# Second SAGE layer in `node_sage`: PSUM layout of the output product, its matmuls, and the two engines that evacuate it

A Trainium2 kernel in raw Bass, reviewed for correctness before it was run.

## The reference

~~~python
import numpy as np
import jax
import jax.numpy as jnp
def _softmax(x, axis=-1):
    return jax.nn.softmax(x, axis=axis)
def _gelu(x):
    return jax.nn.gelu(x, approximate=True)
def _silu(x):
    return jax.nn.silu(x)
def _sigmoid(x):
    return jax.nn.sigmoid(x)
def _layernorm(x, axis=-1, eps=1e-05):
    m = jnp.mean(x, axis=axis, keepdims=True)
    v = jnp.var(x, axis=axis, keepdims=True)
    return (x - m) / jnp.sqrt(v + eps)
def _scatter_add(tgt, idx, src, axis=0):
    return tgt.at[idx].add(src)
def _segment_sum(src, seg, n):
    return jax.ops.segment_sum(src, seg, n)
kernel_name = 'mk_gnn_preln_d4_gnn_r32_38ebb2'
def setup_inputs(seed: int=0):
    np.random.seed(seed)
    _w = jnp.asarray
    def _rec_inputs():
        import jax
        import jax.numpy as jnp
        _gk = jax.random.key(seed)
        x = -0.0003713 + 1 * jax.random.normal(jax.random.fold_in(_gk, 1), (50000, 128), jnp.float32)
        src = jax.random.randint(jax.random.fold_in(_gk, 2), (50000,), 0, 50000, jnp.int32)
        dst = jax.random.randint(jax.random.fold_in(_gk, 3), (50000,), 0, 50000, jnp.int32)
        _o = jnp.argsort(dst, stable=True)
        src = src[_o]
        dst = dst[_o]
        edge_attr_128 = -5.16925e-05 + 1.00005 * jax.random.normal(jax.random.fold_in(_gk, 12), (50000, 128), jnp.float32)
        edge_attr_64 = -8.16379e-05 + 0.999858 * jax.random.normal(jax.random.fold_in(_gk, 13), (50000, 64), jnp.float32)
        edge_weight = jax.random.uniform(jax.random.fold_in(_gk, 15), (50000,), jnp.float32, 0.0, 1)
        return (x, src, dst, edge_attr_128, edge_attr_64, edge_weight)
    x, src, dst, edge_attr_128, edge_attr_64, edge_weight = _rec_inputs()
    def _L0_gnn_setup():
        import jax, jax.numpy as jnp
        import numpy as np
        N = 3125
        R = 8
        HFR = 128
        HTO = 128
        NNZ = 50000
        key = jax.random.key(seed)
        k1, k2, k3, k4, k5 = jax.random.split(key, 5)
        nodes = jax.random.normal(k1, (N, HFR), dtype=jnp.float32)
        rows = jax.random.randint(k2, (NNZ,), 0, N * R)
        cols = jax.random.randint(k3, (NNZ,), 0, N)
        indices = jnp.stack([rows, cols]).astype(jnp.int64)
        values = jax.random.uniform(k4, (NNZ,), dtype=jnp.float32)
        weights = jax.random.normal(k5, (R, HFR, HTO), dtype=jnp.float32) * np.float32(1.0 / np.sqrt(HFR))
        return {'nodes': nodes, 'indices': indices, 'values': values, 'weights': weights}
    _L0_gnn_all = _L0_gnn_setup()
    _L0_gnn_in = {k: v for k, v in _L0_gnn_all.items() if k in ('weights',)}
    del _L0_gnn_all
    def _L1_gnn_setup():
        import jax, jax.numpy as jnp
        import numpy as np
        N_NODES = 50000
        N_EDGES = 25000
        D = 128
        def _layer_norm(h, gamma, beta, eps=1e-05):
            mu = jnp.mean(h, axis=-1, keepdims=True)
            var = jnp.mean(jnp.square(h - mu), axis=-1, keepdims=True)
            return (h - mu) * jax.lax.rsqrt(var + eps) * gamma + beta
        key = jax.random.key(seed)
        ks = jax.random.split(key, 6)
        s1 = 1.0 / np.sqrt(2 * D)
        s2 = 1.0 / np.sqrt(2 * D)
        return {'x': jax.random.normal(ks[0], (N_NODES, D), dtype=jnp.float32), 'edge_index': jax.random.randint(ks[1], (2, N_EDGES), 0, N_NODES, dtype=jnp.int32), 'edge_attr': jax.random.normal(ks[2], (N_EDGES, D), dtype=jnp.float32), 'W1': jax.random.normal(ks[3], (2 * D, 2 * D), dtype=jnp.float32) * s1, 'b1': jnp.zeros((2 * D,), dtype=jnp.float32), 'W2': jax.random.normal(ks[4], (2 * D, D), dtype=jnp.float32) * s2, 'b2': jnp.zeros((D,), dtype=jnp.float32), 'ln_gamma': jnp.ones((D,), dtype=jnp.float32), 'ln_beta': jnp.zeros((D,), dtype=jnp.float32)}
    _L1_gnn_all = _L1_gnn_setup()
    _L1_gnn_in = {k: v for k, v in _L1_gnn_all.items() if k in ('W1', 'b1', 'W2', 'b2', 'ln_gamma', 'ln_beta')}
    del _L1_gnn_all
    def _L2_gnn_setup():
        import jax, jax.numpy as jnp
        import numpy as np
        N_NODES = 3125
        N_EDGES = 50000
        NDIM_IN = 128
        EDIMS = 64
        NDIM_OUT = 128
        NUM_HEADS = 4
        HEAD_DIM = NDIM_OUT // NUM_HEADS
        key = jax.random.key(seed)
        ks = jax.random.split(key, 10)
        in_dim = NDIM_IN + EDIMS
        b1 = float(np.sqrt(6.0 / (in_dim + NDIM_OUT)))
        b2 = float(np.sqrt(6.0 / (NDIM_OUT + NDIM_OUT)))
        bav = float(np.sqrt(6.0 / (NUM_HEADS + HEAD_DIM)))
        return {'nfeats': jax.random.normal(ks[0], (N_NODES, NDIM_IN), dtype=jnp.float32), 'efeats': jax.random.normal(ks[1], (N_EDGES, EDIMS), dtype=jnp.float32), 'src': jax.random.randint(ks[2], (N_EDGES,), 0, N_NODES, dtype=jnp.int32), 'dst': jax.random.randint(ks[3], (N_EDGES,), 0, N_NODES, dtype=jnp.int32), 'W_proj_w': jax.random.uniform(ks[4], (NDIM_OUT, in_dim), jnp.float32, -b1, b1), 'W_proj_b': jnp.zeros((NDIM_OUT,), jnp.float32), 'attn_vec': jax.random.uniform(ks[5], (NUM_HEADS, HEAD_DIM), jnp.float32, -bav, bav), 'W_out_w': jax.random.uniform(ks[6], (NDIM_OUT, NDIM_OUT), jnp.float32, -b2, b2), 'W_out_b': jnp.zeros((NDIM_OUT,), jnp.float32), 'ln_gamma': jnp.ones((NDIM_OUT,), jnp.float32), 'ln_beta': jnp.zeros((NDIM_OUT,), jnp.float32)}
    _L2_gnn_all = _L2_gnn_setup()
    _L2_gnn_in = {k: v for k, v in _L2_gnn_all.items() if k in ('W_proj_w', 'W_proj_b', 'attn_vec', 'W_out_w', 'W_out_b', 'ln_gamma', 'ln_beta')}
    del _L2_gnn_all
    def _L3_gnn_setup():
        import jax, jax.numpy as jnp
        import numpy as np
        N_NODES = 50000
        N_EDGES = 25000
        F_IN = 128
        HIDDEN = 256
        F_OUT = 128
        def _glorot(key, shape):
            fan_in, fan_out = shape
            lim = jnp.sqrt(6.0 / (fan_in + fan_out))
            return jax.random.uniform(key, shape, jnp.float32, -lim, lim)
        def _sage_conv(x, src, dst, W_l, b, W_r, n_nodes):
            agg = jax.ops.segment_sum(x[src], dst, num_segments=n_nodes)
            cnt = jax.ops.segment_sum(jnp.ones((src.shape[0],), x.dtype), dst, num_segments=n_nodes)
            mean = agg / jnp.maximum(cnt, 1.0)[:, None]
            return mean @ W_l + b + x @ W_r
        key = jax.random.key(seed)
        ks = jax.random.split(key, 8)
        x = jax.random.normal(ks[0], (N_NODES, F_IN), jnp.float32)
        edge_index = jax.random.randint(ks[1], (2, N_EDGES), 0, N_NODES, jnp.int64)
        return {'x': x, 'edge_index': edge_index, 'W1_l': _glorot(ks[2], (F_IN, HIDDEN)), 'b1': jnp.zeros((HIDDEN,), jnp.float32), 'W1_r': _glorot(ks[3], (F_IN, HIDDEN)), 'W2_l': _glorot(ks[4], (HIDDEN, F_OUT)), 'b2': jnp.zeros((F_OUT,), jnp.float32), 'W2_r': _glorot(ks[5], (HIDDEN, F_OUT))}
    _L3_gnn_all = _L3_gnn_setup()
    _L3_gnn_in = {k: v for k, v in _L3_gnn_all.items() if k in ('W1_l', 'b1', 'W1_r', 'W2_l', 'b2', 'W2_r')}
    del _L3_gnn_all
    return {'x': x, 'src': src, 'dst': dst, 'edge_attr_128': edge_attr_128, 'edge_attr_64': edge_attr_64, 'edge_weight': edge_weight, 'L0_gnn_weights': _L0_gnn_in['weights'], 'L1_gnn_W1': _L1_gnn_in['W1'], 'L1_gnn_b1': _L1_gnn_in['b1'], 'L1_gnn_W2': _L1_gnn_in['W2'], 'L1_gnn_b2': _L1_gnn_in['b2'], 'L1_gnn_ln_gamma': _L1_gnn_in['ln_gamma'], 'L1_gnn_ln_beta': _L1_gnn_in['ln_beta'], 'L2_gnn_W_proj_w': _L2_gnn_in['W_proj_w'], 'L2_gnn_W_proj_b': _L2_gnn_in['W_proj_b'], 'L2_gnn_attn_vec': _L2_gnn_in['attn_vec'], 'L2_gnn_W_out_w': _L2_gnn_in['W_out_w'], 'L2_gnn_W_out_b': _L2_gnn_in['W_out_b'], 'L2_gnn_ln_gamma': _L2_gnn_in['ln_gamma'], 'L2_gnn_ln_beta': _L2_gnn_in['ln_beta'], 'L3_gnn_W1_l': _L3_gnn_in['W1_l'], 'L3_gnn_b1': _L3_gnn_in['b1'], 'L3_gnn_W1_r': _L3_gnn_in['W1_r'], 'L3_gnn_W2_l': _L3_gnn_in['W2_l'], 'L3_gnn_b2': _L3_gnn_in['b2'], 'L3_gnn_W2_r': _L3_gnn_in['W2_r']}
def reference(x, src, dst, edge_attr_128, edge_attr_64, edge_weight, L0_gnn_weights, L1_gnn_W1, L1_gnn_b1, L1_gnn_W2, L1_gnn_b2, L1_gnn_ln_gamma, L1_gnn_ln_beta, L2_gnn_W_proj_w, L2_gnn_W_proj_b, L2_gnn_attn_vec, L2_gnn_W_out_w, L2_gnn_W_out_b, L2_gnn_ln_gamma, L2_gnn_ln_beta, L3_gnn_W1_l, L3_gnn_b1, L3_gnn_W1_r, L3_gnn_W2_l, L3_gnn_b2, L3_gnn_W2_r):
    import jax
    import jax.numpy as jnp
    def _L0_gnn_ref(nodes, indices, values, weights):
        import jax, jax.numpy as jnp
        import numpy as np
        N = 3125
        R = 8
        HFR = 128
        HTO = 128
        NNZ = 50000
        n = nodes.shape[0]
        r = weights.shape[0]
        rows, cols = (indices[0], indices[1])
        msgs = values[:, None] * nodes[cols]
        agg = jax.ops.segment_sum(msgs, rows, num_segments=n * r)
        agg = agg.reshape(r, n, -1)
        out = jnp.einsum('rij,rnj->ni', weights, agg)
        return jax.nn.relu(out)
    def _L1_gnn_ref(x, edge_index, edge_attr, W1, b1, W2, b2, ln_gamma, ln_beta):
        import jax, jax.numpy as jnp
        import numpy as np
        N_NODES = 50000
        N_EDGES = 25000
        D = 128
        def _layer_norm(h, gamma, beta, eps=1e-05):
            mu = jnp.mean(h, axis=-1, keepdims=True)
            var = jnp.mean(jnp.square(h - mu), axis=-1, keepdims=True)
            return (h - mu) * jax.lax.rsqrt(var + eps) * gamma + beta
        j = edge_index[1]
        agg = jax.ops.segment_sum(edge_attr, j, num_segments=x.shape[0])
        out = jnp.concatenate([x, agg], axis=-1)
        h = jax.nn.silu(out @ W1 + b1)
        h = h @ W2 + b2
        h = _layer_norm(h, ln_gamma, ln_beta)
        return x + h
    def _L2_gnn_ref(nfeats, efeats, src, dst, W_proj_w, W_proj_b, attn_vec, W_out_w, W_out_b, ln_gamma, ln_beta):
        import jax, jax.numpy as jnp
        import numpy as np
        N_NODES = 3125
        N_EDGES = 50000
        NDIM_IN = 128
        EDIMS = 64
        NDIM_OUT = 128
        NUM_HEADS = 4
        HEAD_DIM = NDIM_OUT // NUM_HEADS
        N = nfeats.shape[0]
        H, D = attn_vec.shape
        x = jnp.concatenate([nfeats[src], efeats], axis=1)
        x_proj = (x @ W_proj_w.T + W_proj_b).reshape(-1, H, D)
        e = jnp.sum(x_proj * attn_vec, axis=-1)
        emax = jax.ops.segment_max(e, dst, num_segments=N)
        ex = jnp.exp(e - emax[dst])
        denom = jax.ops.segment_sum(ex, dst, num_segments=N)
        alpha = ex / denom[dst]
        m = (x_proj * alpha[:, :, None]).reshape(-1, H * D)
        h_neigh = jax.ops.segment_sum(m, dst, num_segments=N)
        h = jax.nn.relu((h_neigh + nfeats) @ W_out_w.T + W_out_b)
        mu = jnp.mean(h, axis=-1, keepdims=True)
        var = jnp.mean((h - mu) ** 2, axis=-1, keepdims=True)
        return (h - mu) * jax.lax.rsqrt(var + 1e-05) * ln_gamma + ln_beta
    def _L3_gnn_ref(x, edge_index, W1_l, b1, W1_r, W2_l, b2, W2_r):
        import jax, jax.numpy as jnp
        import numpy as np
        N_NODES = 50000
        N_EDGES = 25000
        F_IN = 128
        HIDDEN = 256
        F_OUT = 128
        def _glorot(key, shape):
            fan_in, fan_out = shape
            lim = jnp.sqrt(6.0 / (fan_in + fan_out))
            return jax.random.uniform(key, shape, jnp.float32, -lim, lim)
        def _sage_conv(x, src, dst, W_l, b, W_r, n_nodes):
            agg = jax.ops.segment_sum(x[src], dst, num_segments=n_nodes)
            cnt = jax.ops.segment_sum(jnp.ones((src.shape[0],), x.dtype), dst, num_segments=n_nodes)
            mean = agg / jnp.maximum(cnt, 1.0)[:, None]
            return mean @ W_l + b + x @ W_r
        src, dst = (edge_index[0], edge_index[1])
        n = x.shape[0]
        h = _sage_conv(x, src, dst, W1_l, b1, W1_r, n)
        h = jax.nn.relu(h)
        out = _sage_conv(h, src, dst, W2_l, b2, W2_r, n)
        return out
    edge_index = jnp.stack([src, dst])
    h = jnp.maximum(_layernorm(x, axis=-1), 0.0)
    x = x + _L0_gnn_ref(h, edge_index, edge_weight, L0_gnn_weights)
    h = jnp.maximum(_layernorm(x, axis=-1), 0.0)
    x = x + _L1_gnn_ref(h, edge_index, edge_attr_128, L1_gnn_W1, L1_gnn_b1, L1_gnn_W2, L1_gnn_b2, L1_gnn_ln_gamma, L1_gnn_ln_beta)
    h = jnp.maximum(_layernorm(x, axis=-1), 0.0)
    x = x + _L2_gnn_ref(h, edge_attr_64, src, dst, L2_gnn_W_proj_w, L2_gnn_W_proj_b, L2_gnn_attn_vec, L2_gnn_W_out_w, L2_gnn_W_out_b, L2_gnn_ln_gamma, L2_gnn_ln_beta)
    h = jnp.maximum(_layernorm(x, axis=-1), 0.0)
    x = x + _L3_gnn_ref(h, edge_index, L3_gnn_W1_l, L3_gnn_b1, L3_gnn_W1_r, L3_gnn_W2_l, L3_gnn_b2, L3_gnn_W2_r)
    return x
_drawn_inputs = setup_inputs
def setup_inputs(seed=0):
    import zlib
    import numpy as np
    out = dict(_drawn_inputs(seed))
    spreads = {'L1_gnn_b1': (0.0, 0.1),
     'L1_gnn_b2': (0.0, 0.1),
     'L1_gnn_ln_gamma': (1.0, 0.2),
     'L1_gnn_ln_beta': (0.0, 0.1),
     'L2_gnn_W_proj_b': (0.0, 0.1),
     'L2_gnn_W_out_b': (0.0, 0.1),
     'L2_gnn_ln_gamma': (1.0, 0.2),
     'L2_gnn_ln_beta': (0.0, 0.1),
     'L3_gnn_b1': (0.0, 0.1),
     'L3_gnn_b2': (0.0, 0.1)}
    factors = {}
    for name, (base, spread) in spreads.items():
        noise = np.random.default_rng([zlib.crc32(name.encode()), seed]).standard_normal(out[name].shape)
        drawn = base * np.exp(spread * noise) if base else spread * noise
        out[name] = jnp.asarray(drawn.astype(out[name].dtype))
    for name, factor in factors.items():
        out[name] = (out[name] * factor).astype(out[name].dtype)
    return out
~~~

## The kernel before

This version failed with a data race:

~~~text
PsumBankConflict: PSUM bank conflict (core 0): DVE READ(sage_op) and the earlier Activation READ(sage_op) both use PSUM bank 4, partitions 0-31, and nothing orders them: the earlier instruction is Activation instruction #5758 and engine DVE is only synchronized with Activation instructions through #5755. Two engines may not access one 2048-byte PSUM bank within the same 32-partition quadrant at the same time, reads included and whether or not their bytes overlap (here partitions 0-127 on Activation and 0-127 on DVE): the bank is one single-ported RAM per partition and the hardware does not arbitrate. On trn2 the NEFF runs to completion and NRT reports TRAINIUM_NC_ERROR_TYPE_PSUM_COLLISION (NRT_EXEC_COMPLETED_WITH_ERR, code 1004), a colliding read can return corrupted data and a colliding Activation or DVE write is mostly dropped; measured for every pairing of a PE write, an Activation read or write and a DVE read or write in one block, clean across quadrants and across banks. Order the two with a semaphore wait, or put them on different banks. (neuron-cc's scheduler fences such pairs, in a pass concourse does not run; Tile serializes the accesses to each PSUM bank.)
Prior Instruction I-14103 : ACT Activation wait:S[sage_out_product]>=1 out=[dt.float32@sage_g4_set:[[2048, 128], [1, 512]]] in=[dt.float32@sage_op_set:[[1024, 128], [256, 4], [1, 128]], 0, 1, 0] func=ActivationFunctionType.Copy  update:S[sage_g4_ready]++1
[cut]
~~~

Parts that the change does not touch are left out, as marked.

~~~python
from contextlib import ExitStack
import numpy as np
import concourse.bass as bass
from concourse import mybir
P = 128
T = 4
R = 4
EPS = 1e-5
TABLES = 2
HEADS = 4
FAR = 1e30
F32 = mybir.dt.float32
I32 = mybir.dt.int32
U32 = mybir.dt.uint32
ALU = mybir.AluOpType
ACT = mybir.ActivationFunctionType
AX = mybir.AxisListType
class Step:
    def __init__(self, i, b):
        self.i, self.b = i, b
        self.static = isinstance(i, int)
        self.n = i * R + b
# ... lines 23 to 50 left out
class Scope:
    def __init__(self, nc, ctx, name):
        self.nc, self.ctx, self.name, self.all_sems = nc, ctx, name, []
    def sb(self, name, shape, dt=F32):
        return self.ctx.enter_context(self.nc.sbuf_tensor(f"{self.name}_{name}", shape, dt))
    def ps(self, name, shape):
        return self.ctx.enter_context(self.nc.psum_tensor(f"{self.name}_{name}", shape, F32))
    def sem(self, name):
        self.all_sems.append(self.ctx.enter_context(self.nc.semaphore(f"{self.name}_{name}")))
# ... lines 60 to 77 left out
def setup(nc, g, C):
    with ExitStack() as ctx:
        s = Scope(nc, ctx, "setup")
        Z = 2048
# ... lines 82 to 85 left out
        for table in g["tables"]:
            W = table.shape[1]
# ... lines 88 to 120 left out
        def _(dve):
# ... lines 122 to 128 left out
            for key in ("src", "dst"):
                dve.tensor_scalar(g[key + "_spare"][:, :], g[key + "_f"][:, :], -1.0, g["spare_f"][:, 0:1],
                                  ALU.mult, ALU.add)
def edge_sum(nc, g, C, name, tables, by, gather=None, load=None, weighted=False, first=False, extra=None):
    steps = C // T
    X = {None: 0, "ones": 1, "exp": HEADS}[extra]
    W = D = P
    W = D + X
    with ExitStack() as ctx:
# ... lines 138 to 148 left out
        totals = s.sb("totals", [P, R, T, W])
        id_rows = s.ps("id_rows", [P, 2, T, P])
        sums = s.ps("sums", [P, 2, T, 256])
        staged, gathered, weighed = s.sem("staged"), s.sems("gathered"), s.sem("weighed")
        id_rows_ready, same_ready, earlier_ready = s.sem("id_rows_ready"), s.sem("same_ready"), s.sem("earlier_ready")
# ... lines 154 to 172 left out
        def _(act):
            def stage(st):
# ... lines 175 to 181 left out
                if gather:
                    wait(act, gathered[r], st.landed(moved, back=R))
                    act.activation(gather_idx[:, r, :], gather[1][:, st.tiles()], ACT.Copy)
                if not first:
                    for k in range(TABLES):
                        wait(act, added[k], st.count(16 * T // TABLES, back=R))
                    act.activation(target[:, r, :], g[by + "_target"][:, st.tiles()], ACT.Copy)
                if weighted:
                    act.activation(factor[:, r, :], g["weight"][:, st.tiles()], ACT.Copy)
                if extra == "exp":
                    act.activation(more[:, r].rearrange("p t h -> p (t h)"), g["exps"][:, st.tiles(HEADS)], ACT.Copy)
                act.activation(ids[:, r, :], g[by + "_f"][:, st.tiles()], ACT.Copy).then_inc(staged, 1)
            def weigh(st):
                r = st.ring()
                wait(act, gathered[r], st.landed(moved))
                for t in range(T):
                    last = act.activation(messages[:, r, t, :], messages[:, r, t, :], ACT.Copy,
                                          scale=factor[:, r, t:t + 1])
                last.then_inc(weighed, 1)
            def evacuate(st):
                wait(act, summed, st.count())
                for k in range(TABLES):
                    wait(act, added[k], st.count(16 * T // TABLES, back=R))
                act.activation(totals[:, st.ring()], sums[:, st.ring(2), :, 0:W], ACT.Copy).then_inc(totals_ready, 1)
            stages = [(0, stage), (3, evacuate)]
            if weighted:
# ... lines 208 to 210 left out
        def _(pool):
# ... lines 212 to 222 left out
            def add_tile(t):
                def emit(st):
# ... lines 225 to 229 left out
                    pool.indirect_dma_start(
                        out=tables[k], out_offset=bass.IndirectOffsetOnAxis(target[:, r, t:t + 1], 0),
                        in_=totals[:, r, t, :], in_offset=None, compute_op=ALU.add,
                    ).then_inc(added[k], 16)
                return emit
# ... lines 235 to 270 left out
        def _(dve):
            def compare(st):
# ... lines 273 to 282 left out
                wait(dve, earlier_ready, st.count())
                dve.tensor_reduce(n_earlier[:, q, :], earlier[:, q], AX.X, ALU.add).then_inc(counted, 1)
                wait(dve, counted, st.count())
                dve.scalar_tensor_tensor(out=shift[:, q, :], in0=n_earlier[:, q, :], scalar=1.0,
# ... lines 287 to 289 left out
                for k in range(TABLES):
                    wait(dve, added[k], st.count(16 * T // TABLES, back=R))
                dve.tensor_tensor(target[:, r, :], shift[:, q, :], ids[:, r, :], ALU.add).then_inc(target_ready, 1)
                dve.tensor_tensor(g[by + "_target"][:, st.tiles()], shift[:, q, :], ids[:, r, :],
                                  ALU.add).then_inc(target_kept, 1)
            def scale_heads(st):
                r = st.ring()
# ... lines 297 to 308 left out
class NodePhase:
# ... lines 310 to 339 left out
    def norm(self, lag, name, x, x_ready, out, func, out_free):
# ... lines 341 to 359 left out
        def power(pool):
            def run(st):
                r = st.ring()
                wait(pool, moments_ready, st.count())
                wait(pool, normed, st.count(back=R))
                pool.tensor_scalar(var[:, r, :], moments[:, r, :, 1], EPS, None, ALU.add).then_inc(var_ready, 1)
                wait(pool, var_ready, st.count())
                pool.tensor_tensor(rstd[:, r, :], var[:, r, :], g["minus_half"][:, 0:T], ALU.pow).then_inc(rstd_ready, 1)
# ... lines 368 to 392 left out
    def turn(self, lag, name, x, x_ready, psum, free, width=P):
# ... lines 394 to 403 left out
        def copy(act):
            def run(st):
                wait(act, in_psum, st.count())
                wait(act, free, st.count(back=2))
                act.activation(turned[:, st.ring(2)], psum[0:width], ACT.Copy).then_inc(ready, 1)
            return run
        self.at("pe", lag, transpose)
# ... lines 411 to 462 left out
def add_tables(n, lag, a, b, landed, name):
    ready = n.s.sem(name + "_ready")
    def emit(dve):
        def run(st):
            landed_wait(*landed)(dve, st)
            dve.tensor_tensor(a[:, st.ring()], a[:, st.ring()], b[:, st.ring()], ALU.add).then_inc(ready, 1)
        return run
    n.at("dve", lag, emit)
    return ready
def node_rel(nc, g, C):
    with ExitStack() as ctx:
# ... lines 474 to 480 left out
        agg_ready = add_tables(n, 1, a, b, (a_l, b_l), "agg")
        tp, op = n.s.ps("tp", [P, T, P]), n.s.ps("op", [P, 2, T, P])
        product, x1_ready = n.s.sem("product"), n.s.sem("x1_ready")
        turned, turned_ready = n.turn(2, "agg", a, ready_wait(agg_ready), tp, product)
# ... lines 485 to 495 left out
        def residual(dve):
            def run(st):
# ... lines 498 to 502 left out
                dve.scalar_tensor_tensor(out=x1[:, r], in0=op[:, st.ring(2)], scalar=0.0, in1=x[:, r],
                                         op0=ALU.max, op1=ALU.add).then_inc(x1_ready, 1)
            return run
        n.at("pe", 3, multiply)
# ... lines 507 to 512 left out
        def join(pool):
            def run(st):
# ... lines 515 to 517 left out
                stored_wait(xhs)(pool, st)
                pool.tensor_tensor(xh[:, r], x1[:, r], h[:, r], ALU.add).then_inc(xh_ready, 1)
            return run
        n.at("pool", 7, join)
# ... lines 522 to 526 left out
def node_mlp(nc, g, C):
    with ExitStack() as ctx:
# ... lines 529 to 534 left out
        h, h_l = n.load("h", g["h1"], h_readers)
        tp, op = s.ps("tp", [P, T, P]), s.ps("op", [P, T, P])
        tp2, hid_ps, yp = s.ps("tp2", [P, T, P]), s.ps("hid_ps", [P, 2, T * P]), s.ps("yp", [P, T, P])
        tp3 = s.ps("tp3", [P, T, P])
        hid = s.sb("hid", [P, 2, 2, T * P])
        z, zn, base, x2, h2, y = (n.buf(k) for k in ("z", "zn", "base", "x2", "h2", "y"))
        hid_product, hid_ready, out_product = s.sem("hid_product"), s.sem("hid_ready"), s.sem("out_product")
# ... lines 542 to 550 left out
        def skip(pool):
            def run(st):
                r = st.ring()
                landed_wait(x_l)(pool, st)
                wait(pool, x2_ready, st.count(back=R))
                pool.tensor_tensor(base[:, r], x[:, r], over(g["beta_mlp"]), ALU.add).then_inc(base_ready, 1)
            return run
        def hidden(pe):
            def run(st):
# ... lines 560 to 563 left out
                for m in range(2):
                    for k, turned in enumerate((hT, aT)):
                        last = pe.matmul(hid_ps[:, m, :], g["w1_mlp"][:, k, m * P:(m + 1) * P],
                                         turned[:, q].rearrange("p t n -> p (t n)"), start=(k == 0), stop=(k == 1))
                last.then_inc(hid_product, 1)
            return run
        def silu(act):
            def run(st):
                wait(act, hid_product, st.count())
                wait(act, out_product, st.count(back=2))
                for m in range(2):
                    last = act.activation(hid[:, st.ring(2), m, :], hid_ps[:, m, :], ACT.Silu, bias=g["b1_mlp"][:, m:m + 1])
                last.then_inc(hid_ready, 1)
            return run
        def output(pe):
            def run(st):
# ... lines 580 to 582 left out
                for t in range(T):
                    for m in range(2):
                        last = pe.matmul(op[:, t, :], hid[:, q, m, t * P:(t + 1) * P], g["w2_mlp"][:, m, :],
                                         start=(m == 0), stop=(m == 1))
                last.then_inc(out_product, 1)
            return run
        def bias(dve):
            def run(st):
                wait(dve, out_product, st.count())
                wait(dve, zn_ready, st.count(back=R))
                dve.tensor_tensor(z[:, st.ring()], op[:, :, :], over(g["b2_mlp"]), ALU.add).then_inc(z_ready, 1)
            return run
        n.at("pool", 6, skip)
# ... lines 596 to 601 left out
        def join(dve):
            def run(st):
# ... lines 604 to 609 left out
                wait(dve, h2_ready, st.count(back=R))
                dve.tensor_tensor(x2[:, r], zn[:, r], base[:, r], ALU.add).then_inc(x2_ready, 1)
            return run
        n.at("dve", 7, join)
# ... lines 614 to 626 left out
        def project_bias(dve):
            def run(st):
                wait(dve, y_product, st.count())
                stored_wait(ys)(dve, st)
                dve.tensor_tensor(y[:, st.ring()], yp[:, :, :], over(g["b_proj"]), ALU.add).then_inc(y_ready, 1)
            return run
        n.at("pe", 10, project)
# ... lines 634 to 638 left out
def edge_project(nc, g, C):
    steps, D, EF = C // T, P, g["edge_attr_64"].shape[1]
    with ExitStack() as ctx:
# ... lines 642 to 644 left out
        attr, attrT = s.sb("attr", [P, R, T, EF]), s.sb("attrT", [EF, 2, T, P])
        tp, op = s.ps("tp", [EF, 2, T, P]), s.ps("op", [P, 2, T, D])
        staged, gathered, loaded = s.sem("staged"), s.sems("gathered"), s.sems("loaded")
        in_psum, turned, product = s.sem("in_psum"), s.sem("turned"), s.sem("product")
# ... lines 649 to 673 left out
        def _(act):
            def stage(st):
                wait(act, gathered[st.ring()], st.landed(16 * T, back=R))
                act.activation(idx[:, st.ring(), :], g["src_i"][:, st.tiles()], ACT.Copy).then_inc(staged, 1)
            def copy(st):
                wait(act, in_psum, st.count())
                wait(act, product, st.count(back=2))
                act.activation(attrT[:, st.ring(2)], tp[:, st.ring(2)], ACT.Copy).then_inc(turned, 1)
            pipeline(act, steps, [(0, stage), (1, copy)])
        @block.tensor
# ... lines 684 to 699 left out
        def _(dve):
            def score(st):
# ... lines 702 to 704 left out
                wait(dve, stored[r], st.landed(16, back=R))
                dve.tensor_tensor(xp[:, r], op[:, q], y[:, r], ALU.add).then_inc(xp_ready, 1)
                wait(dve, xp_ready, st.count())
                dve.tensor_tensor(prod[:, q], xp[:, r], over(g["attn"]), ALU.mult).then_inc(prod_ready, 1)
                wait(dve, prod_ready, st.count())
                dve.tensor_reduce(g["scores"][:, st.tiles(HEADS)],
                                  prod[:, q].rearrange("p t (h d) -> p (t h) d", h=HEADS), AX.X, ALU.add
                                  ).then_inc(scored, 1)
            pipeline(dve, steps, [(3, score)])
            dve.wait_ge(scored, steps)
def edge_max(nc, g, C):
    steps = C // T
    H = HEADS
    with ExitStack() as ctx:
# ... lines 719 to 724 left out
        low, merged, lot = s.sb("low", [P, C * H]), s.sb("merged", [P, C * H]), s.sb("lot", [P, 2, C * H])
        id_rows, score_rows = s.ps("id_rows", [P, T, P]), s.ps("score_rows", [P, T * H, P])
        cleared, low_ready, staged, spread = s.sem("cleared"), s.sem("low_ready"), s.sem("staged"), s.sem("spread")
        same_ready, away_ready = s.sem("same_ready"), s.sem("away_ready")
# ... lines 729 to 751 left out
        def _(act):
            def stage(st):
                q = st.ring(2)
                wait(act, written, st.count(16 * T, back=2))
                act.activation(ids[:, q, :], g["dst_f"][:, st.tiles()], ACT.Copy)
                act.activation(target[:, q, :], g["dst_target"][:, st.tiles()], ACT.Copy)
                act.activation(own[:, q, :], g["dst_i"][:, st.tiles()], ACT.Copy)
                act.activation(sc[:, q].rearrange("p t h -> p (t h)"), g["scores"][:, st.tiles(H)],
                               ACT.Copy).then_inc(staged, 1)
            pipeline(act, steps, [(0, stage)])
        @block.tensor
# ... lines 763 to 776 left out
        def _(dve):
            dve.memset(low[:, :], -FAR).then_inc(low_ready, 1)
            def tile_max(st):
# ... lines 780 to 783 left out
                wait(dve, same_ready, st.count())
                dve.tensor_scalar(away[:, q], away[:, q], -1.0, FAR, ALU.add, ALU.mult).then_inc(away_ready, 1)
                wait(dve, away_ready, st.count())
                for t in range(T):
                    last = dve.tensor_tensor(masked[:, q, t * H:(t + 1) * H, :], score_rows[:, t * H:(t + 1) * H, :],
                                             away[:, q, t, :].unsqueeze(1).to_broadcast([P, H, P]), ALU.add)
                last.then_inc(masked_ready, 1)
                wait(dve, masked_ready, st.count())
# ... lines 792 to 823 left out
def edge_exp(nc, g, C):
    steps, H = C // T, HEADS
    with ExitStack() as ctx:
        s = Scope(nc, ctx, "exp")
        own, seen = s.sb("own", [P, R, T], I32), s.sb("seen", [P, R, T * H])
        staged, fetched, differ, done = s.sem("staged"), s.sems("fetched"), s.sem("differ"), s.sem("done")
        block = s.block()
        @block.gpsimd
        def _(pool):
            def fetch(st):
                r = st.ring()
                wait(pool, staged, st.count())
                wait(pool, differ, st.count(back=R))
                for t in range(T):
                    pool.indirect_dma_start(
                        out=seen[:, r, t * H:(t + 1) * H], out_offset=None, in_=g["max_tables"][0],
                        in_offset=bass.IndirectOffsetOnAxis(own[:, r, t:t + 1], 0)).then_inc(fetched[r], 16)
            pipeline(pool, steps, [(1, fetch)])
            all_landed(pool, fetched, steps, 16 * T)
        @block.vector
        def _(dve):
            def subtract(st):
                r = st.ring()
                wait(dve, fetched[r], st.landed(16 * T))
                dve.tensor_tensor(g["exps"][:, st.tiles(H)], g["scores"][:, st.tiles(H)], seen[:, r, :],
                                  ALU.subtract).then_inc(differ, 1)
            pipeline(dve, steps, [(2, subtract)])
        @block.scalar
        def _(act):
            def stage(st):
                wait(act, fetched[st.ring()], st.landed(16 * T, back=R))
                act.activation(own[:, st.ring(), :], g["dst_i"][:, st.tiles()], ACT.Copy).then_inc(staged, 1)
            pipeline(act, steps, [(0, stage)])
            act.wait_ge(differ, steps)
            act.activation(g["exps"][:, :], g["exps"][:, :], ACT.Exp).then_inc(done, 1)
            act.wait_ge(done, 1)
def node_attn(nc, g, C):
    H = HEADS
    with ExitStack() as ctx:
        n = NodePhase(nc, ctx, g, C, "attn")
        s = n.s
        W = P + H
        a_readers, b_readers, x_readers, h_readers = [], [], [], []
        a, a_l = n.load("a", table_cols(g["agg_attn"][0], C), a_readers, W)
        b, b_l = n.load("b", table_cols(g["agg_attn"][1], C), b_readers, W)
        x, x_l = n.load("x", g["x2"], x_readers, lag=4)
        h, h_l = n.load("h", g["h2"], h_readers)
        den, inv = s.sb("den", [P, R, T * H]), s.sb("inv", [P, R, T * H])
        v, z, zn, x3, h3 = (n.buf(k) for k in ("v", "z", "zn", "x3", "h3"))
        tp, op = s.ps("tp", [P, T, P]), s.ps("op", [P, 2, T, P])
        den_ready, inv_ready, divided, v_ready = s.sem("den_ready"), s.sem("inv_ready"), s.sem("divided"), s.sem("v_ready")
        product, biased, z_ready, scaled = s.sem("product"), s.sem("biased"), s.sem("z_ready"), s.sem("scaled")
        shifted, x3_ready = s.sem("shifted"), s.sem("x3_ready")
        agg_ready = add_tables(n, 1, a, b, (a_l, b_l), "agg")
        b_readers.append(agg_ready)
        a_readers += [divided, den_ready]
        def divide(dve):
            def run(st):
                r = st.ring()
                wait(dve, agg_ready, st.count())
                dve.tensor_scalar(den[:, r].rearrange("p (t h) -> p t h", h=H), a[:, r, :, P:W], 1.0, None,
                                  ALU.max).then_inc(den_ready, 1)
                wait(dve, den_ready, st.count())
                dve.reciprocal(inv[:, r], den[:, r]).then_inc(inv_ready, 1)
                wait(dve, inv_ready, st.count())
                wait(dve, vT_ready, st.count(back=R))
                for t in range(T):
                    last = dve.tensor_tensor(v[:, r, t].rearrange("p (h d) -> p h d", h=H),
                                             a[:, r, t, 0:P].rearrange("p (h d) -> p h d", h=H),
                                             inv[:, r, t * H:(t + 1) * H].unsqueeze(2).to_broadcast([P, H, P // H]), ALU.mult)
                last.then_inc(divided, 1)
                wait(dve, divided, st.count())
                landed_wait(h_l)(dve, st)
                dve.tensor_tensor(v[:, r], v[:, r], h[:, r], ALU.add).then_inc(v_ready, 1)
            return run
        n.at("dve", 1, divide)
        h_readers.append(v_ready)
        vT, vT_ready = n.turn(2, "v", v, ready_wait(v_ready), tp, product)
        def multiply(pe):
            def run(st):
                q = st.ring(2)
                wait(pe, vT_ready, st.count())
                wait(pe, biased, st.count(back=2))
                for t in range(T):
                    last = pe.matmul(op[:, q, t, :], vT[:, q, t, :], g["w_out"][:, :], start=True, stop=True)
                last.then_inc(product, 1)
            return run
        def bias_relu(dve):
            def run(st):
                r = st.ring()
                wait(dve, product, st.count())
                wait(dve, zn_ready, st.count(back=R))
                dve.tensor_tensor(z[:, r], op[:, st.ring(2)], over(g["b_out"]), ALU.add).then_inc(biased, 1)
                wait(dve, biased, st.count())
                dve.tensor_scalar(z[:, r], z[:, r], 0.0, None, ALU.max).then_inc(z_ready, 1)
            return run
        n.at("pe", 3, multiply)
        n.at("dve", 4, bias_relu)
        zn_ready = n.norm(4, "ln1", z, ready_wait(z_ready), zn, ACT.Identity,
                          lambda e, st: wait(e, x3_ready, st.count(back=R)))
        def join(dve):
            def run(st):
                r = st.ring()
                wait(dve, zn_ready, st.count())
                dve.tensor_tensor(zn[:, r], zn[:, r], over(g["gamma_attn"]), ALU.mult).then_inc(scaled, 1)
                wait(dve, scaled, st.count())
                dve.tensor_tensor(zn[:, r], zn[:, r], over(g["beta_attn"]), ALU.add).then_inc(shifted, 1)
                wait(dve, shifted, st.count())
                landed_wait(x_l)(dve, st)
                stored_wait(x3s)(dve, st)
                wait(dve, h3_ready, st.count(back=R))
                dve.tensor_tensor(x3[:, r], zn[:, r], x[:, r], ALU.add).then_inc(x3_ready, 1)
            return run
        n.at("dve", 6, join)
        x_readers.append(x3_ready)
        h3_ready = n.norm(6, "ln2", x3, ready_wait(x3_ready), h3, ACT.Relu, lambda e, st: stored_wait(h3s)(e, st))
        x3s = n.store(7, "x3", x3, x3_ready, g["x3"])
        h3s = n.store(8, "h3", h3, h3_ready, g["h3"])
        n.run()
def node_sage(nc, g, C):
    with ExitStack() as ctx:
        n = NodePhase(nc, ctx, g, C, "sage")
        s = n.s
        W = P + 1
        a_readers, b_readers, x_readers, h_readers = [], [], [], []
        a, a_l = n.load("a", table_cols(g["agg_sage1"][0], C), a_readers, W)
        b, b_l = n.load("b", table_cols(g["agg_sage1"][1], C), b_readers, W)
        x, x_l = n.load("x", g["x3"], x_readers)
        h, h_l = n.load("h", g["h3"], h_readers)
        mean, g4, r4 = n.buf("mean"), n.buf("g4"), n.buf("r4")
        hid = s.sb("hid", [P, 2, 2, T * P])
        count = s.sb("count", [P, R, T])
        tp, tp2 = s.ps("tp", [P, T, P]), s.ps("tp2", [P, T, P])
        hid_ps, op = s.ps("hid_ps", [P, 2, T * P]), s.ps("op", [P, T, 2 * P])
        count_ready, inv_ready, mean_ready = s.sem("count_ready"), s.sem("inv_ready"), s.sem("mean_ready")
        hid_product, hid_ready, out_product = s.sem("hid_product"), s.sem("hid_ready"), s.sem("out_product")
        g4_ready, base_ready, r4_ready = s.sem("g4_ready"), s.sem("base_ready"), s.sem("r4_ready")
        agg_ready = add_tables(n, 1, a, b, (a_l, b_l), "agg")
        b_readers.append(agg_ready)
        def average(dve):
            def run(st):
                r = st.ring()
                wait(dve, agg_ready, st.count())
                dve.tensor_scalar(count[:, r, :], a[:, r, :, P], 1.0, None, ALU.max).then_inc(count_ready, 1)
                wait(dve, count_ready, st.count())
                dve.reciprocal(g["inv_count"][:, st.tiles()], count[:, r, :])
                dve.reciprocal(count[:, r, :], count[:, r, :]).then_inc(inv_ready, 1)
                wait(dve, inv_ready, st.count())
                wait(dve, mT_ready, st.count(back=R))
                dve.tensor_tensor(mean[:, r], a[:, r, :, 0:P], count[:, r, :].unsqueeze(2).to_broadcast([P, T, P]),
                                  ALU.mult).then_inc(mean_ready, 1)
            return run
        n.at("dve", 1, average)
        a_readers.append(mean_ready)
        mT, mT_ready = n.turn(2, "mean", mean, ready_wait(mean_ready), tp, hid_product)
        hT, hT_ready = n.turn(2, "h", h, landed_wait(h_l), tp2, hid_product)
        h_readers.append(hT_ready)
        def skip(pool):
            def run(st):
                landed_wait(x_l)(pool, st)
                stored_wait(r4s)(pool, st)
                pool.tensor_tensor(r4[:, st.ring()], x[:, st.ring()], over(g["b2_sage"]), ALU.add).then_inc(base_ready, 1)
            return run
        def hidden(pe):
            def run(st):
                q = st.ring(2)
                wait(pe, hT_ready, st.count())
                wait(pe, mT_ready, st.count())
                wait(pe, hid_ready, st.count(back=1))
                for m in range(2):
                    for k, turned in enumerate((mT, hT)):
                        last = pe.matmul(hid_ps[:, m, :], g["w1_sage"][:, k, m * P:(m + 1) * P],
                                         turned[:, q].rearrange("p t n -> p (t n)"), start=(k == 0), stop=(k == 1))
                last.then_inc(hid_product, 1)
            return run
        def relu(act):
            def run(st):
                wait(act, hid_product, st.count())
                wait(act, out_product, st.count(back=2))
                for m in range(2):
                    last = act.activation(hid[:, st.ring(2), m, :], hid_ps[:, m, :], ACT.Relu, bias=g["b1_sage"][:, m:m + 1])
                last.then_inc(hid_ready, 1)
            return run
        def output(pe):
            def run(st):
                q = st.ring(2)
                wait(pe, hid_ready, st.count())
                wait(pe, g4_ready, st.count(back=1))
                wait(pe, r4_ready, st.count(back=1))
                for t in range(T):
                    for m in range(2):
                        last = pe.matmul(op[:, t, :], hid[:, q, m, t * P:(t + 1) * P], g["w2_sage"][:, m, :],
                                         start=(m == 0), stop=(m == 1))
                last.then_inc(out_product, 1)
            return run
        def split(dve):
            def run(st):
                r = st.ring()
                wait(dve, out_product, st.count())
                wait(dve, base_ready, st.count())
                dve.tensor_tensor(r4[:, r], r4[:, r], op[:, :, P:2 * P], ALU.add).then_inc(r4_ready, 1)
            return run
        def copy(act):
            def run(st):
                wait(act, out_product, st.count())
                stored_wait(g4s)(act, st)
                act.activation(g4[:, st.ring()], op[:, :, 0:P], ACT.Copy).then_inc(g4_ready, 1)
            return run
        n.at("pool", 2, skip)
        x_readers.append(base_ready)
        n.at("pe", 3, hidden)
        n.at("act", 3, relu)
        n.at("pe", 4, output)
        n.at("dve", 4, split)
        n.at("act", 4, copy)
        g4s = n.store(5, "g4", g4, g4_ready, g["g4"])
        r4s = n.store(5, "r4", r4, r4_ready, g["r4"])
        n.run()
def node_out(nc, g, C):
    with ExitStack() as ctx:
        n = NodePhase(nc, ctx, g, C, "out")
        s = n.s
        a_readers, b_readers, x_readers = [], [], []
        a, a_l = n.load("a", table_cols(g["agg_sage2"][0], C), a_readers)
        b, b_l = n.load("b", table_cols(g["agg_sage2"][1], C), b_readers)
        x, x_l = n.load("x", g["r4"], x_readers)
        y, inv = n.buf("y"), s.sb("inv", [P, R, T])
        staged, scaled, y_ready = s.sem("staged"), s.sem("scaled"), s.sem("y_ready")
        agg_ready = add_tables(n, 1, a, b, (a_l, b_l), "agg")
        def stage(act):
            def run(st):
                wait(act, scaled, st.count(back=R))
                act.activation(inv[:, st.ring(), :], g["inv_count"][:, st.tiles()], ACT.Copy).then_inc(staged, 1)
            return run
        def scale(act):
            def run(st):
                r = st.ring()
                wait(act, agg_ready, st.count())
                wait(act, staged, st.count())
                stored_wait(ys)(act, st)
                for t in range(T):
                    last = act.activation(y[:, r, t, :], a[:, r, t, :], ACT.Copy, scale=inv[:, r, t:t + 1])
                last.then_inc(scaled, 1)
            return run
        def add(pool):
            def run(st):
                r = st.ring()
                wait(pool, scaled, st.count())
                landed_wait(x_l)(pool, st)
                pool.tensor_tensor(y[:, r], y[:, r], x[:, r], ALU.add).then_inc(y_ready, 1)
            return run
        n.at("act", 0, stage)
        n.at("act", 1, scale)
        n.at("pool", 2, add)
        a_readers.append(scaled)
        b_readers.append(agg_ready)
        x_readers.append(y_ready)
        ys = n.store(3, "y", y, y_ready, g["out"])
        n.run()
def build(nc, g, C):
    N = P * C
    with ExitStack() as ctx:
        def sb(name, shape, dt=F32):
            g[name] = ctx.enter_context(nc.sbuf_tensor(name, shape, dt))
            return g[name]
        def dram(name, shape):
            return nc.dram_tensor(name, shape, F32, kind="Internal").ap()
        for name in ("h0", "h1", "xh", "x2", "h2", "y2", "xp", "x3", "h3", "g4", "r4"):
            g[name] = dram("rows_" + name, (N, P))
        for name, width in (("rel", P), ("mlp", P), ("attn", P + HEADS), ("sage1", P + 1), ("sage2", P)):
            g["agg_" + name] = [dram(f"agg_{name}{k}", (N + P, width)) for k in range(TABLES)]
        g["tables"] = [t for k in list(g) if k.startswith("agg_") for t in g[k]]
        g["max_tables"] = [dram(f"maxima{t}", (N + P, HEADS)) for t in range(T)]
        for key in ("src", "dst"):
            sb(key + "_i", [P, C], I32)
            for form in ("_f", "_spare", "_target"):
                sb(key + form, [P, C])
        sb("weight", [P, C])
        sb("scores", [P, C * HEADS])
        sb("exps", [P, C * HEADS])
        sb("inv_count", [P, C])
        sb("ident", [P, P])
        sb("before", [P, P])
        sb("ones", [P, 1])
        sb("minus_half", [P, T])
        sb("spare_i", [P, 1], I32)
        sb("spare_f", [P, 1])
        loads = []
        def const(name, shape, dram_ap):
            sb(name, shape)
            loads.append((g[name][:], dram_ap))
        const("w_rel", [P, P], g["L0_w"])
        const("w1_mlp", [P, 2, 2 * P], g["L1_gnn_W1"].rearrange("(k p) n -> p k n", p=P))
        const("w2_mlp", [P, 2, P], g["L1_gnn_W2"].rearrange("(k p) n -> p k n", p=P))
        const("b1_mlp", [P, 2], g["L1_b1"])
        E = g["edge_attr_64"].shape[1]
        const("w_node", [P, P], g["L2_w_proj"][0:P, :])
        const("w_edge", [E, P], g["L2_w_proj"][P:P + E, :])
        const("w_out", [P, P], g["L2_w_out"])
        sb("w1_sage", [P, 2, 2 * P])
        sb("w2_sage", [P, 2, 2 * P])
        for k, half in enumerate(("l", "r")):
            loads.append((g["w1_sage"][:, k, :], g["L3_gnn_W1_" + half]))
            loads.append((g["w2_sage"][:, :, k * P:(k + 1) * P], g["L3_gnn_W2_" + half].rearrange("(k p) n -> p k n", p=P)))
        const("b1_sage", [P, 2], g["L3_b1"])
        for name, key in (("b2_mlp", "L1_gnn_b2"), ("gamma_mlp", "L1_gnn_ln_gamma"), ("beta_mlp", "L1_gnn_ln_beta"),
                          ("b_proj", "L2_gnn_W_proj_b"), ("attn", "L2_attn"), ("b_out", "L2_gnn_W_out_b"),
                          ("gamma_attn", "L2_gnn_ln_gamma"), ("beta_attn", "L2_gnn_ln_beta"), ("b2_sage", "L3_gnn_b2")):
            const(name, [P, P], g[key].rearrange("(o n) -> o n", o=1).to_broadcast([P, P]))
        g["loads"] = loads
        setup(nc, g, C)
        node_norm(nc, g, C)
        edge_sum(nc, g, C, "rel_sum", g["agg_rel"], "src", gather=(g["h0"], g["dst_i"]), weighted=True, first=True)
        node_rel(nc, g, C)
        edge_sum(nc, g, C, "mlp_sum", g["agg_mlp"], "dst", load=g["edge_attr_128"], first=True)
        node_mlp(nc, g, C)
        edge_project(nc, g, C)
        edge_max(nc, g, C)
        edge_exp(nc, g, C)
        edge_sum(nc, g, C, "attn_sum", g["agg_attn"], "dst", load=g["xp"], extra="exp")
        node_attn(nc, g, C)
        edge_sum(nc, g, C, "sage1_sum", g["agg_sage1"], "dst", gather=(g["h3"], g["src_i"]), extra="ones")
        node_sage(nc, g, C)
        edge_sum(nc, g, C, "sage2_sum", g["agg_sage2"], "dst", gather=(g["g4"], g["src_i"]))
        node_out(nc, g, C)
def kernel(**inputs):
    import concourse.bacc as bacc
    from concourse.bass_utils import run_bass_kernel_spmd
    nodes, D = inputs["x"].shape
    edges = inputs["src"].shape[0]
    C = -(-(max(nodes, edges) + 1) // (P * T)) * T
    def padded(a, value=0):
        a = np.asarray(a)
        return np.concatenate([a, np.full((P * C - a.shape[0],) + a.shape[1:], value, a.dtype)])
    halves = lambda b: np.ascontiguousarray(np.asarray(b).reshape(2, P).T)
    arrays = {
        "x": padded(inputs["x"]),
# ... lines 1161 to 1177 left out
    g = {name: nc.dram_tensor(name, a.shape, mybir.dt.from_np(a.dtype), kind="ExternalInput").ap()
         for name, a in arrays.items()}
    g["out"] = nc.dram_tensor("out", (P * C, D), F32, kind="ExternalOutput").ap()
# ... lines 1181 to 1184 left out
~~~

## The change

The hidden activations are multiplied by both halves of `w2_sage`. The left half becomes `g4`, which is aggregated over the edges afterwards, and the right half is added to the residual `r4`. The product tile is laid out as `[P, 2, T, P]`, half first, so that each half of all four node tiles fills one PSUM bank. ScalarE copies half 0 out while VectorE adds half 1 to `r4`, each from its own bank.

~~~diff
--- before.py
+++ after.py
@@ -953,9 +953,9 @@
         mean, g4, r4 = n.buf("mean"), n.buf("g4"), n.buf("r4")
         hid = s.sb("hid", [P, 2, 2, T * P])
         count = s.sb("count", [P, R, T])
         tp, tp2 = s.ps("tp", [P, T, P]), s.ps("tp2", [P, T, P])
-        hid_ps, op = s.ps("hid_ps", [P, 2, T * P]), s.ps("op", [P, T, 2 * P])
+        hid_ps, op = s.ps("hid_ps", [P, 2, T * P]), s.ps("op", [P, 2, T, P])
         count_ready, inv_ready, mean_ready = s.sem("count_ready"), s.sem("inv_ready"), s.sem("mean_ready")
         hid_product, hid_ready, out_product = s.sem("hid_product"), s.sem("hid_ready"), s.sem("out_product")
         g4_ready, base_ready, r4_ready = s.sem("g4_ready"), s.sem("base_ready"), s.sem("r4_ready")
         agg_ready = add_tables(n, 1, a, b, (a_l, b_l), "agg")
@@ -1010,25 +1010,26 @@
                 wait(pe, hid_ready, st.count())
                 wait(pe, g4_ready, st.count(back=1))
                 wait(pe, r4_ready, st.count(back=1))
                 for t in range(T):
-                    for m in range(2):
-                        last = pe.matmul(op[:, t, :], hid[:, q, m, t * P:(t + 1) * P], g["w2_sage"][:, m, :],
-                                         start=(m == 0), stop=(m == 1))
+                    for half in range(2):
+                        for m in range(2):
+                            last = pe.matmul(op[:, half, t, :], hid[:, q, m, t * P:(t + 1) * P],
+                                             g["w2_sage"][:, m, half * P:(half + 1) * P], start=(m == 0), stop=(m == 1))
                 last.then_inc(out_product, 1)
             return run
         def split(dve):
             def run(st):
                 r = st.ring()
                 wait(dve, out_product, st.count())
                 wait(dve, base_ready, st.count())
-                dve.tensor_tensor(r4[:, r], r4[:, r], op[:, :, P:2 * P], ALU.add).then_inc(r4_ready, 1)
+                dve.tensor_tensor(r4[:, r], r4[:, r], op[:, 1], ALU.add).then_inc(r4_ready, 1)
             return run
         def copy(act):
             def run(st):
                 wait(act, out_product, st.count())
                 stored_wait(g4s)(act, st)
-                act.activation(g4[:, st.ring()], op[:, :, 0:P], ACT.Copy).then_inc(g4_ready, 1)
+                act.activation(g4[:, st.ring()], op[:, 0], ACT.Copy).then_inc(g4_ready, 1)
             return run
         n.at("pool", 2, skip)
         x_readers.append(base_ready)
         n.at("pe", 3, hidden)
~~~

## The check

The check is the build for the chip, then a run in the instruction-level simulator with its race detector on. The run must end, and the outputs must be finite and agree with the reference within bounds. The ways it can end:

A. it passes
B. a data race: two accesses to the same memory (SBUF, PSUM or DRAM) that nothing orders, a PSUM bank conflict among them
C. a semaphore race: a wait that different increments can meet, or an increment or clear that is not ordered with a wait and can change what the wait sees
D. deadlock or hang: instructions wait on each other for ever, whether the build finds the cycle, the simulator stops, or the run times out
E. NaN or inf turns up in an output or on the way
F. wrong values: finite, but they differ from the reference by more than the check allows
G. a read of memory that was never written or still holds another tile's data, or an access out of bounds
H. the build refuses the kernel: no space, an operand or instruction that the hardware rules do not allow, or a check of the builder such as low-precision accumulation
I. the chip stops the program with an error

## The review, before the run

**PSUM banks of `op`.** In the old layout each node tile took 256 floats and a bank held two tiles with both halves, so the two readers met in one bank. Now `op[:, 0]` is T*P = 512 fp32, which is 2048 bytes and exactly one bank. `op[:, 1]` is the next one.

The base must be bank-aligned. `tp` and `tp2` take one bank each and `hid_ps` takes two, so `op` starts at bank 4, as the earlier report shows. ScalarE therefore reads bank 4 and VectorE bank 5. The total is 12 KiB of 16, unchanged.

**PE against the readers.** `op` is single-buffered. `output` waits `g4_ready` and `r4_ready` with `back=1`, so both banks are drained before PE writes again. Both readers wait `out_product`, incremented by the last of 16 matmuls. PE completes in order, so that one increment covers both halves.

**Accumulation bits.** The PSUM page of the Trainium skill says a starting matmul clears the written bits, not the data, of its whole bank. Each (t, half) group runs m=0 then m=1 back to back, and no other group in that bank opens between them. Tile 1's start clears only the bits of tile 0's finished sum. Interleaving the halves alternates banks and is harmless.

**Shapes and operands.** The stationary operand is `hid[:, q, m, t*P:(t+1)*P]`, 128 by 128. The moving operand is `w2_sage[:, m, half*P:(half+1)*P]`, 128 by 128. The output `op[:, half, t, :]` matches. `build` puts `W2_l` in columns 0 to 127 and `W2_r` in 128 to 255, so half 0 feeds `g4` and half 1 feeds `r4`. Both evacuations are [P, T, P] on each side, and the VectorE add has a single PSUM input.

**Other banks of the phase.**
- `tp` and `tp2`: written by PE, read by ScalarE through `turn`, which earlier phases already ran.
- `hid_ps`: PE waits `hid_ready` `back=1`, and `relu` waits `hid_product`.

**SBUF reuse over 98 steps.**
- `hid` has two slots; `relu` waits `out_product` `back=2`.
- `g4`: ScalarE waits `stored_wait(g4s)` before rewriting a slot.
- `r4`: GpSimd waits `stored_wait(r4s)`, VectorE waits `base_ready`, and the store follows `r4_ready`.
- `mean`: VectorE waits `mT_ready` `back=R`.
- `a` is reloaded after `mean_ready`, which follows both earlier reads of `a` on VectorE.
- `inv_count` is written without its own increment, but the next VectorE instruction increments `inv_ready`, and the reader is in a later phase.

**Deadlock.** In trip i, PE runs output(i-4), hidden(i-3), transposes(i-2). `output` needs `hid_ready` for i-4 and the two drains for i-5, all issued in trip i-1. ScalarE's `relu`(i-3) needs `hid_product` from PE's current trip. VectorE's `split`(i-4) needs `out_product` from the current trip, whose transposes need `mean_ready`(i-2) from VectorE's previous trip. There is no cycle.

**What runs next for the first time.** `sage2_sum` is gather, unweighted, not first, no extra. Each option ran in some earlier sum, but this combination did not, and parts of that code are cut.

`node_out` has clean orders. `scale` waits `agg_ready`, `staged` and `stored_wait(ys)`. `inv` is restaged after `scaled` `back=R`. GpSimd waits `scaled` and the load. The store follows `y_ready`.

**Numerics.** Dividing after the `W2_l` product is linear, so aggregating `g4` and scaling by `inv_count` equals the reference. The residual `x3 + b2 + hid@W2_r` is complete. The attention floor `max(den, 1.0)` is sound, because the recorded maximum contributes exp(0) = 1 and nodes without edges have zero sums. Arithmetic is fp32 and index copies stay far below 2^24.

**Least trust.** End-to-end values deserve the least, because the earlier run stopped before any output could be compared. The cut lines of `edge_sum` in its last configuration come next.

Chances: A 0.83, B 0.05, C 0.01, D 0.02, E 0.01, F 0.06, G 0.01, H 0.01, I 0.00.

Forecast: A

## The result

The version passed the check.

## Why

**The two readers of `op`.** In the failed run both engines waited on `out_product` and then read one bank. The report gives ScalarE's pattern as `[[1024, 128], [256, 4], [1, 128]]`: four runs of 128 floats, 256 apart. Two node tiles filled a bank, so each half lay in both banks of `op`.

The new declaration is `s.ps("op", [P, 2, T, P])`. One half is 4 * 128 = 512 fp32, or 2048 bytes. The PSUM tiles that `node_sage` declares before it are `tp` (2 KiB), `tp2` (2 KiB) and `hid_ps` (4 KiB), all whole banks. If they are placed in order from bank 0, `op` starts on bank 4, and the report does put bank 4 in `op`.

ScalarE then reads `op[:, 0]` in one bank while VectorE reads `op[:, 1]` in the next. No semaphore between the two is needed. A shape of `[P, T, 2, P]` would have kept the old addresses and the old conflict. The failed try and this pass decide the point.

**PE against the readers.** `op` has a single copy. Before step n, `output` has both `wait(pe, g4_ready, st.count(back=1))` and `wait(pe, r4_ready, st.count(back=1))`, so both banks are drained. Without the `r4_ready` line, PE could write a bank that VectorE still reads. Whether `hid_ready` would by itself cover ScalarE's read depends on the order of ScalarE's stages within a trip, which left-out lines set. In the other direction, `last.then_inc(out_product, 1)` sits on the last of 4 * 2 * 2 = 16 matmuls, so it covers both halves.

**Accumulation.** Each bank holds four groups, one per node tile. A starting matmul clears the written bits of the whole bank, as the PSUM page of the Trainium skill states, and leaves the data.

The loops `for t`, `for half`, `for m` finish one group's pair before the next group starts in that bank. With `m` outermost, tile 3's start would clear the bits of tiles 0 to 2. On a chip their `m == 1` products would then overwrite the first partial sums, giving finite wrong values (not run).

**Which half goes where.** `build` puts `L3_gnn_W2_l` in columns 0 to 127 and `L3_gnn_W2_r` in 128 to 255. The matmul takes `half * P:(half + 1) * P`. Half 0 therefore reaches `g4`, which is aggregated, and half 1 reaches `r4`. Swapped halves would have the same shapes and raise no race, and only the comparison with the reference would show them (not run).

**Slots over the trips.** There are 98 steps, since C = 392. `g4` is rewritten only after `stored_wait(g4s)(act, st)`. `r4` is rewritten after `stored_wait(r4s)(pool, st)`, and VectorE adds to it after `base_ready`. `hid` has two slots, guarded by `wait(act, out_product, st.count(back=2))`.

**What is not settled.** No run leaves out one of these waits, so none is shown to be necessary. The margin of the output comparison is not shown. The pass covers the left-out lines of `pipeline`, `edge_sum` and `turn` only as a whole. An ordering wait with the old layout, the other remedy in the report, was not run.

## On a chip

The PSUM page of the Trainium skill reports that two engines reading different banks at once ran clean on trn2, which supports the new layout, but this kernel is not shown to have run on a chip. Nothing shown tells how close the outputs come to the bounds there, or whether the real timing of engines and DMAs exposes anything the simulated run did not.

## The review in hindsight

The forecast was right. The deciding step was the byte count: "`op[:, 0]` is T*P = 512 fp32, which is 2048 bytes and exactly one bank." The review then checked that the base is bank-aligned, without which each half would straddle two banks and the old conflict could return.

It also did not stop at the reported conflict. It checked that both drains stand before the next write by PE, that each accumulation pair closes before the next opens in its bank, and that the weight columns match the halves.

One step is worded too strongly. "`op` starts at bank 4, as the earlier report shows" goes beyond the report, which only says that bank 4 is one of the banks `op` uses. The start follows from the sizes of `tp`, `tp2` and `hid_ps`, together with an allocation in order, which is assumed.

The 0.06 on wrong values was reasonable, since no output comparison of an earlier run was shown.

## What to carry to other kernels

When two engines read one PSUM tile at the same time, compute the bank of every byte each of them reads: disjoint columns are not enough. Putting the reader's index outermost of the free dimensions gives each reader its own banks if each part is a whole number of 2048-byte banks and the tile starts on a bank boundary. After such a change of layout, check again that the writer waits for every reader, that accumulation groups in one bank do not interleave, and that the weight slices still match the outputs.
